# A change to a kernel

A Trainium2 kernel in raw Bass. Each change is traced through the code before it is run; then its result is given, and at the end why.

## The inputs

From the reference program:

~~~python
kernel_name = 'mk_seq_postln_d1_jaxref_r8_557d6e'
~~~

The reference program's inputs, by name, type and shape:

~~~text
L0_attn_x: float32 [8, 512, 128]
L0_attn_Wq: float32 [128, 128]
L0_attn_Wk: float32 [128, 64]
L0_attn_Wv: float32 [128, 64]
L0_attn_Wo: float32 [128, 128]
L0_attn_lambda_q1: float32 [4]
L0_attn_lambda_k1: float32 [4]
L0_attn_lambda_q2: float32 [4]
L0_attn_lambda_k2: float32 [4]
L0_attn_rms_w: float32 [8]
L0_ffn_router_w: float32 [128, 8]
L0_ffn_router_b: float32 [8]
L0_ffn_w1: float32 [8, 128, 1024]
L0_ffn_w2: float32 [8, 512, 128]
~~~

## The kernel

This version passes the check below. Parts that the changes do not touch are left out, as marked.

~~~python
import math
from contextlib import ExitStack
import numpy as np
import concourse.bass as bass
from concourse import mybir
F32 = mybir.dt.float32
BF16 = mybir.dt.bfloat16
U32 = mybir.dt.uint32
I32 = mybir.dt.int32
ALU = mybir.AluOpType
ACT = mybir.ActivationFunctionType
AX = mybir.AxisListType
B, T, E = 8, 512, 128
P = 128
H, KVH = 16, 8
HD = E // H // 2
NI = T // P
# ... lines 18 to 25 left out
Q_PART = [0, 0, 0, 1, 1, 2]
K_PART = [0, 1, 2, 0, 1, 0]
TERMS = len(Q_PART)
L = 64
NB = T // L
KROWS = TERMS * HD
MAXROWS = 3
VW = 2 * HD + 1
SUPER = KVH // 2
NS = B * SUPER
# ... lines 36 to 38 left out
LAG = 2
PHASES = NS + LAG
STEPS = [(0, 1), (2, 3), (3, 2), (4, 5), (5, 4), (6, 7), (7, 6), (8, 8)]
PIECES = [(0, 0, 256), (0, 256, T), (2, 448, T), (1, 64, 288), (1, 288, T), (4, 384, T), (3, 128, T), (5, 192, T),
          (6, 320, T), (7, 256, T)]
# ... lines 44 to 49 stand in the diff
NSLOT = B * T // SLOT + NX - 1
NTILE = B * T // P
PAD = T + SLOT
REGION = B * T + PAD
GROUP_BATCH = [B - 3, B - 2, B - 1]
FULL = [-((NX * (SLOT - 1) - T * (b + 1)) // SLOT) for b in GROUP_BATCH[:2]]
COUNT = [FULL[0], FULL[1] - FULL[0], NSLOT - FULL[1]]
FIRST = [0, FULL[0], FULL[1]]
BLOCKS = B * T // P + NX - 1 - 2 * FULL[1]
SHORT = 2 * COUNT[2] - BLOCKS
PAIRS = COUNT[2] - SHORT
ORDER = list(range(COUNT[2]))
COLUMN = list(range(FIRST[2])) + [FIRST[2] + i for i in ORDER]
WIDE = [2] * FIRST[2] + [2 if i < PAIRS else 1 for i in ORDER]
def before(j, steps):
    return sum(steps(i) for i in range(j))
# ... lines 66 to 71 left out
def outs_before(j, par):
    return before(j, lambda i: 16 * WIDE[i] if i % 2 == par else 0)
SORTED_ROWS = NX * REGION + PAD
RING = 4
WRING = 10
# ... lines 77 to 97 stand in the diff
                    for k in range(steps):
                        yield name, b, k
            else:
                k = (g - SUPER * b - lag) * NU + u - first
                if 0 <= k < steps:
# ... lines 103 to 109 stand in the diff
def uses(g, t):
    found = []
    for slot, name, lag in PAIR_USES:
        if slot == t and 0 <= g - lag < NS and (name, g - lag) not in TAIL_NO:
            found.append((name, g - lag))
    for slot, name, lag in BATCH_USES:
        b = (g - lag) // SUPER
        if slot == t and (g - lag) % SUPER == 0 and 1 <= b < B:
# ... lines 118 to 123 left out
def rings():
    nat, st, nat_out, st_out = {}, {}, 0, 0
    nat_at, st_at = [], []
    for g in range(PHASES):
        for t in range(NC):
            if g < NS:
# ... lines 130 to 133 left out
            if 0 <= g - LAG < NS:
# ... lines 135 to 148 left out
NAT_NO, ST_NO, NAT_OUT, ST_OUT = rings()
NAT_RING, ST_RING = 3, 4
def build(nc, xT, x, wq, wv, wo, lam, rms, router_w, router_b, w12, c_rope, c_sign, c_ident, c_mask, c_tri, c_iota,
          c_rows, c_pad, out):
    with ExitStack() as ctx:
        def sb(name, shape, dt=F32):
            return ctx.enter_context(nc.sbuf_tensor(name, shape, dt))
        def bank(name, width=512):
# ... lines 157 to 167 stand in the diff
        unit_h = bits[:, 1, :].rearrange("p (h m) -> p h m", h=2)
        mask_h, turned_h = (bits[:, 2 + 2 * i:4 + 2 * i, :].rearrange("p h (n t) -> p h n t", n=2) for i in range(2))
        tri = sb("tri", [P, 2, P], BF16)
        iota = sb("iota", [P, 4 * 16 + 2 * NX + NX * NX + 5 * 16 + SLOT // P + 1 + NTILE])
        wq_s = sb("wq_s", [P, 4, P])
        sign = sb("sign", [P, P])
        wv_s = sb("wv_s", [P, KVH * 2 * HD])
        wo_s = sb("wo_s", [P, P])
        wo_n = sb("wo_n", [P, P])
        lam_s = sb("lam_s", [P, 4, HD])
        lam_p = sb("lam_p", [P, 2, HD])
# ... lines 179 to 184 left out
        half = sb("half", [P, NI])
        xt_s = sb("xt_s", [P, T])
        xr = sb("xr", [P, 4, T])
        rot = sb("rot", [P, 2, T])
        rest = sb("rest", [P, 2, T])
        parts = sb("parts", [P, 2, 3, T], BF16)
        v_aug = sb("v_aug", [P, 2, KVH, NB, 32])
        qd = sb("qd", [P, 2, 2, 2, T], BF16)
        kd = sb("kd", [P, 2, 2, 2, T], BF16)
# ... lines 194 to 198 left out
        work = sb("work", [P, NU * T])
        prob = work[:, :].rearrange("p (i r t) -> p i r t", i=NC, r=2)
        ot = sb("ot", [P, T])
# ... lines 202 to 207 left out
        at = sb("at", [P, NI * KVH * 4, 2 * HD])
# ... lines 209 to 225 left out
        BT = [P, NI, NX]
        logit = sb("logit", BT)
        less = sb("less", BT)
        chance = sb("chance", BT)
# ... lines 230 to 279 left out
        xr_flat = xr[:, :, :].rearrange("p i t -> p (i t)")
# ... lines 281 to 292 left out
        banks = [bank(f"bank{i}") for i in range(8)]
        nat_b, st_b, pv_b = banks[0:3], banks[3:7], banks[7]
# ... lines 295 to 297 left out
        s_sign = sem("s_sign")
        s_rope = sem("s_rope")
        s_spread = sem("s_spread")
        s_early = sem("s_early")
        s_rows = sem("s_rows")
        s_const = sem("s_const")
        s_kminus = sem("s_kminus")
        s_xt = sem("s_xt")
        s_xn = sem("s_xn")
        s_half = sem("s_half")
        s_mzero = sem("s_mzero")
        s_vzero = sem("s_vzero")
        s_lam = sem("s_lam")
        s_lexp = sem("s_lexp")
# ... lines 312 to 317 stand in the diff
        s_qd = [sem(f"s_qd{i}") for i in range(SUPER)]
        s_kd = [sem(f"s_kd{i}") for i in range(SUPER)]
        s_nat = sem("s_nat")
        s_nfree = sem("s_nfree")
        s_mt = sem("s_mt")
        s_msp = sem("s_msp")
        s_mw = sem("s_mw")
        s_mrow = [sem(f"s_mrow{i}") for i in range(SUPER)]
        s_st = sem("s_st")
        s_sfree = sem("s_sfree")
# ... lines 328 to 368 left out
        def wait(eng, s, n):
            if not isinstance(n, int) or n > 0:
                eng.wait_ge(s, n)
        def nat_wait(eng, no):
            if no >= NAT_RING:
                eng.wait_ge(s_nfree, NAT_OUT[no - NAT_RING])
        def st_wait(eng, no):
            if no >= ST_RING:
                eng.wait_ge(s_sfree, ST_OUT[no - ST_RING])
        def place(name, n):
            if (name, n) in TAIL_NO:
                return pv_b, s_tail, TAIL_NO[name, n], s_tfree
            if name in FOR_DVE:
                return nat_b[NAT_NO[name, n] % NAT_RING], s_nat, NAT_NO[name, n], s_nfree
            return st_b[ST_NO[name, n] % ST_RING], s_st, ST_NO[name, n], s_sfree
        def emptied(eng, name, n):
            if (name, n) in TAIL_NO:
                eng.wait_ge(s_tfree, TAIL_NO[name, n] + 1)
            elif name in FOR_DVE:
                eng.wait_ge(s_nfree, NAT_OUT[NAT_NO[name, n]])
            else:
                eng.wait_ge(s_sfree, ST_OUT[ST_NO[name, n]])
        def batch_of(g, lag):
            b = (g - lag) // SUPER
            return b if (g - lag) % SUPER == 0 and 0 <= b < B else None
# ... lines 394 to 402 left out
        consts = [(ident[:, :], c_ident), (wo_s[:, :], wo),
                  (lam_s[:, :, :].rearrange("p a d -> p (a d)"), lam.partition_broadcast(P)), (rms_s[:, :], rms),
                  (rw_s[:, :], router_w), (rb_s[:, :], router_b.partition_broadcast(P)),
                  (tri[:, :, :], c_tri), (iota[:, :], c_iota),
                  (row_u[:, :, :].rearrange("p j a -> p (j a)"), c_rows)]
# ... lines 408 to 420 stand in the diff
                write_part(eng, bn, a, part)
        def group_of(s, r):
            return L * (s % SUPER // 2) + L // 2 * r
        def load_rows(eng, dst, s, a, done):
# ... lines 425 to 431 stand in the diff
        def written(a, batches):
            return STORED * batches - (EARLY if a and batches else 0)
        LOADED = 16 * 2
        MAXED = 16 * 2
        @block.sync
        def _(sp):
            def max_out(s):
                wait(sp, s_sfree, ST_OUT[ST_NO["turn_max", s]])
                for j in range(2):
                    sp.dma_start(max_rows[s, :, :, :, j].rearrange("r k v q l -> (r k v) q l"),
                                 mturn[:, L * j:L * j + L]).then_inc(s_mw, 16)
            def max_in(s):
                wait(sp, s_mw, 32 * (s + 1))
                for r in range(2):
                    lo = group_of(s, r) + KROWS
# ... lines 447 to 452 stand in the diff
                    wait(sp, s_st, ST_NO["exp", s - SUPER, NU - 1] + 1)
                for a, dst, done in ((1, kd, s_kd), (0, qd, s_qd)):
                    if s or a:
                        wait(sp, s_written[a], written(a, b + 1))
                        load_rows(sp, dst, s, a, done[q])
            sp.dma_start(bits[:, :, :], c_mask).then_inc(s_bits, 16)
            write_parts(sp, 0, 0)
            write_part(sp, 0, 1, 2)
            sp.wait_ge(s_kminus, 1)
            sp.wait_ge(s_early, EARLY)
            operands(0)
            sp.wait_ge(s_first, 3)
            sp.dma_start(xt_s[:, :], xT[:, 1]).then_inc(s_xt, 16)
            for g in range(PHASES):
                if g == 2:
                    sp.dma_start(x_sorted[NX * REGION:SORTED_ROWS, :], c_pad).then_inc(s_spare, 16)
                if g + 1 < NS:
# ... lines 470 to 475 stand in the diff
                        write_parts(sp, batch_of(g, a - 3), a)
                b = batch_of(g, -2)
                if b and b + 1 < B:
                    wait(sp, s_sfree, ST_OUT[ST_NO["v", b]])
                    sp.dma_start(xt_s[:, :], xT[:, b + 1]).then_inc(s_xt, 16)
                for b in range(B - 1):
                    if g == SUPER * b + (CHAIN_SHORT if b == B - 2 else CHAIN)["wo"][0] + 1:
                        emptied(sp, "wo", b)
                        sp.dma_start(xn[:, :, :], x[(b + 1) * T:(b + 2) * T, :].rearrange("(i p) d -> p i d", p=P))\
                            .then_inc(s_xn, 16)
            def weights(j):
                if j in FIRST:
                    sp.wait_ge(s_es, FIRST.index(j) + 1)
                if j == RING:
                    sp.wait_ge(s_pv, NPV * NS)
                wait(sp, s_y, j - WRING + 1)
                c = COLUMN[j]
                row = sp.value_load(es_i[0:1, c:c + 1], min_val=0, max_val=(NX - 1) * P)
                sp.dma_start(w_slots[j % WRING], w12[bass.ds(row, P), :]).then_inc(s_wg[j % WRING], 16)
            AHEAD = {RING: list(range(RING, FIRST[2])), FIRST[2]: [FIRST[2]]}
            BEHIND, k = {}, FIRST[2] + 1
            for j in range(FIRST[2], NSLOT):
                BEHIND[j] = list(range(k, min(k + 1 + (j - FIRST[2]) % 2, NSLOT, j + WRING)))
# ... lines 499 to 505 stand in the diff
                    sp.wait_ge(s_spare, 16)
                    for e in range(NX):
                        row = sp.value_load(pad_i[0:1, e:e + 1], min_val=0, max_val=SORTED_ROWS - PAD)
                        sp.dma_start(x_sorted[bass.ds(row, PAD), :], c_pad).then_inc(s_padded, 16)
                for k in AHEAD.get(j, []):
                    weights(k)
                if j in FIRST:
                    i = FIRST.index(j)
                    if i == 2:
                        wait(sp, s_padded, 16 * NX)
                    wait(sp, s_base, i + 1)
                    wait(sp, s_scat[i], 16 * NI * (1 if i else GROUP_BATCH[0] + 1))
                if j >= RING:
                    wait(sp, s_ln, ln_before(j - RING) + 1 + WIDE[j - RING])
                c = COLUMN[j]
                row = sp.value_load(base_i[0:1, c:c + 1], min_val=0, max_val=SORTED_ROWS - SLOT)
                sp.dma_start(xs[:, j % RING, 0:WIDE[j], :], x_sorted[bass.ds(row, P * WIDE[j]), :]
                             .rearrange("(a p) d -> p a d", p=P)).then_inc(s_xs[j % RING], 16)
                for k in BEHIND.get(j, []):
                    weights(k)
            for par in range(2):
                sp.wait_ge(s_outs[par], outs_before(NSLOT, par))
        @block.tensor
        def _(pe):
            def nat_bank(s, u):
                return nat_b[NAT_NO["max", s, u] % NAT_RING]
            def st_bank(s, u):
                return st_b[ST_NO["exp", s, u] % ST_RING]
            def mask(bk, lo, h, wide, table, first, step, cols, start):
                for c in range(2):
                    pe.matmul(bk[L * c:L * c + L, :].rearrange("p (n t) -> p n t", t=L)[:, first:first + step * (wide - 1) + 1:step, cols],
                              unit_h[lo:lo + L // 2, h, :], table[lo:lo + L // 2, h, 0:wide, cols],
                              start=start, stop=True, skip_group_check=not start)
            def nat_mask(s, u):
                i = CH[u // 2]
                bk, lo = nat_bank(s, u), group_of(s, u % 2)
                first, step, wide = (NB - 1 - i, i, 2) if 0 < i < NB else (NB - 1, 1, 1)
                mask(bk, lo, 0, wide, mask_h, first, step, slice(0, L), True)
                mask(bk, lo, 1, wide, mask_h, first, step, slice(L // 2, L), False)
            def nat_part(s, u, second):
                i = CH[u // 2]
                bk, lo, wa = nat_bank(s, u), group_of(s, u % 2), L * (NB - i)
                n, cols, keys = (i - 1, slice(wa, T), T - wa) if second else (NB - 1 - i, slice(0, wa), wa)
# ... lines 549 to 553 left out
            def st_mask(s, u):
                i = CH[u // 2]
                bk, lo = st_bank(s, u), group_of(s, 1 - u % 2)
# ... lines 557 to 559 left out
            def st_part(s, u, second):
                i = CH[u // 2]
                bk, lo, wa = st_bank(s, u), group_of(s, 1 - u % 2), L * (NB - i)
                n, cols, queries = (NB - i, slice(wa, T), slice(wa, T)) if second else (i, slice(0, wa), slice(L * i, T))
# ... lines 564 to 569 left out
            def scores(g, u):
                i = CH[u // 2]
                has_nat, has_st = g < NS, 0 <= g - LAG < NS
                if has_nat:
                    if u == 0:
                        wait(pe, s_kd[g % SUPER], LOADED * (g // SUPER + 1))
                        wait(pe, s_qd[g % SUPER], LOADED * (g // SUPER + 1))
                    nat_wait(pe, NAT_NO["max", g, u])
                    nat_mask(g, u)
                if has_st:
                    s = g - LAG
                    if u == 0:
                        wait(pe, s_mrow[s % SUPER], MAXED * (s // SUPER + 1))
                    st_wait(pe, ST_NO["exp", s, u])
                    st_mask(s, u)
                order = [0] if i == 0 else [1] if i == NB else [0, 1] if 2 * i > NB else [1, 0]
                for second in order:
# ... lines 587 to 590 left out
                    if has_st:
                        m = st_part(g - LAG, u, second)
                        if second == order[-1]:
                            m.then_inc(s_st, 1)
            def pv(s, piece):
                kv, vb = 2 * (s % SUPER), (s // SUPER) % 2
                step, lo, hi = PIECES[piece]
                of = STEPS[step]
                wait(pe, s_sfree, ST_OUT[ST_NO["exp", s, 2 * max(of) + 1]])
                if piece == 0:
                    wait(pe, s_ot, s)
                    if s % SUPER == 0 and s:
                        wait(pe, s_sfree, ST_OUT[ST_NO["v", s // SUPER]])
                for v in range(2):
                    pos = of[v]
                    kb = CH[pos] if v == 0 else NB - CH[pos]
                    for r in range(2):
                        t = 2 * v + r
                        back = L * kb if v == 0 else 0
                        m = pe.matmul(pv_b[32 * t:32 * t + 32, lo:hi], v_aug[:, vb, kv + v, kb, :],
# ... lines 611 to 628 stand in the diff
                for i in range(NI):
                    m = pe.matmul(bk[:, L * i:L * i + L], xt_s[:, i * P:(i + 1) * P], wv_s[:, :], start=True, stop=True)
                return m
            def use(name, n):
                bk, done, no, _ = place(name, n)
                if (name, n) in TAIL_NO:
                    wait(pe, s_tfree, no)
                elif name in FOR_DVE:
# ... lines 637 to 639 left out
                if name == "turn_max":
                    wait(pe, s_msp, 4 * (n + 1))
                    m = pe.transpose(bk[0:96, 0:P // 2].bitcast(BF16),
                                     msplit[:, :, :, :].rearrange("p c k q -> p (c k q)"), ident_b[:, :])
                elif name == "turn_ot":
                    wait(pe, s_const, ALL_CONST)
                    wait(pe, s_ot, n + 1)
                    for i in range(NI):
                        m = pe.transpose(bk[:, i * P:(i + 1) * P], ot[:, i * P:(i + 1) * P], ident[:, :])
                elif name == "turn_attn":
                    wait(pe, s_post, 4 * n + 4)
                    for i in range(NI):
                        m = pe.transpose(bk[:, i * P:(i + 1) * P],
                                         dn[:, 16 * i:16 * i + 16, :].rearrange("p n v -> p (n v)"), ident[:, :])
                elif name == "wo":
                    pe.wait_ge(s_won, 1)
                    emptied(pe, "turn_attn", n)
                    for i in range(NI):
                        m = pe.matmul(bk[:, i * P:(i + 1) * P], dt_s[:, i * P:(i + 1) * P], wo_n[:, :],
                                      start=True, stop=True)
                elif name == "turn_x1":
                    wait(pe, s_x1, 4 * n + 4)
                    for i in range(NI):
                        m = pe.transpose(bk[:, i * P:(i + 1) * P], x1_all[:, NI * n + i, 0:E], ident[:, :])
                elif name == "router":
                    emptied(pe, "turn_x1", n)
                    for i in range(NI):
                        m = pe.matmul(bk[:, i * P:(i + 1) * P].rearrange("p (c e) -> p c e", e=NX),
                                      x1t[:, i * P:(i + 1) * P], over(rw_s[:, :], [P, P // NX, NX], 1),
                                      start=True, stop=True)
                elif name == "rank":
                    wait(pe, s_rt, RT_STEPS * n + 8)
                    own = bk[:, 0:NI * NX].rearrange("p (i e) -> p i e", i=NI)
                    pe.matmul(own, tri[:, 0, :], chosen[:, n % 2, :, :], start=True, stop=True)
                    for i in range(NI - 1):
                        shape = [P, NI - 1 - i, NX]
                        m = pe.matmul(own[:, i + 1:NI, :], tri[:, 1, :], over(chosen[:, n % 2, i, :], shape, 1),
                                      start=False, stop=True, skip_group_check=True)
                    if n:
                        m = pe.matmul(own, tri[:, 1, :], over(cnt[:, n, :], [P, NI, NX], 1), start=False, stop=True,
                                      skip_group_check=True)
                    if n in GROUP_BATCH:
                        m = pe.matmul(bk[:, NI * NX:NI * NX + NX], tri[:, 1, :], cnt[:, n + 1, :], start=True, stop=True)
# ... lines 683 to 703 stand in the diff
                for t in range(NC):
                    for u in (2 * t, 2 * t + 1):
# ... lines 706 to 711 stand in the diff
                    if 0 <= g - LAG - 1 < NS:
                        for piece in PV_TAIL_AT.get(t, []):
                            pv(g - LAG - 1, piece)
            def turn_x(j):
                k, n = j // RING, j % RING
                if j == 0:
                    wait(pe, s_sfree, ST_OUT[-1])
                wait(pe, s_xs[n], 16 * (k + 1))
                wait(pe, s_xst, j)
                for a in range(WIDE[j]):
                    m = pe.transpose(banks[4][:, a * P:(a + 1) * P], xs[:, n, a, 0:E], ident[:, :])
                m.then_inc(s_xturn, 1)
            def hidden(j, between=None):
# ... lines 725 to 729 left out
                for f in range(NF):
                    wait(pe, s_u, NF * (j - 1) + f + 1)
                    for h in range(2):
                        m = pe.matmul(banks[f][:, h * SLOT:h * SLOT + P * WIDE[j]],
# ... lines 734 to 738 left out
            def down(j):
# ... lines 740 to 743 left out
                for a in range(WIDE[j]):
                    for f in range(NF):
                        m = pe.matmul(banks[5 + n % 2][:, a * P:(a + 1) * P],
# ... lines 747 to 784 left out
        def _(act):
            nc.scalar.dma_start(spread_s[0:12, :], c_rope).then_inc(s_rope, 16)
            nc.scalar.dma_start(wq_s[:, :, :], wq).then_inc(s_wq, 16)
            nc.scalar.dma_start(sign[:, :], c_sign).then_inc(s_sign, 16)
            nc.scalar.dma_start(wv_s[:, :], wv).then_inc(s_wv, 16)
            def exp(s, u):
                pos, r = u // 2, 1 - u % 2
                no = ST_NO["exp", s, u]
                wait(act, s_st, no + 1)
# ... lines 794 to 796 left out
                nc.scalar.activation(prob[:, pos, r, :], st_b[no % ST_RING][:, :], ACT.Exp,
                                     scale=HD ** -0.5).then_inc(s_sfree, 1)
            def take_v(src, bn, done):
                for j in range(2):
                    for h in range(2):
                        nc.scalar.activation(v_aug[L * j:L * j + L, bn % 2, :, h:NB:2, VW * j:VW * j + 2 * HD],
                                             src[L * h:L * h + L, 0:NI * L]
                                             .rearrange("p (i k v) -> p k i v", k=KVH, v=2 * HD),
                                             ACT.Copy).then_inc(done, 1)
            def take(name, n):
                if name in FOR_DVE:
                    return
                bk, done, no, free = place(name, n)
                wait(act, done, no + 1)
                if name == "v":
                    wait(act, s_pv, NPV * SUPER * (n - 1))
                    take_v(bk, n, s_sfree)
                    return
                if name == "turn_max":
                    wait(act, s_mw, 32 * n)
                    dst, src = mturn[:, :], bk[0:96, 0:P // 2].bitcast(BF16)
                elif name == "turn_ot":
                    q = n % SUPER
                    if q == 0 and n:
                        wait(act, s_post, 4 * (n // SUPER - 1) + 1)
                    dst = on_s[:, :, 2 * q:2 * q + 2, :, :].rearrange("p i k r c -> p i (k r) c")
                    src = bk[:, :].rearrange("p (i t c) -> p i t c", i=NI, t=4)[:, :, :, 0:2 * VW]
                elif name == "turn_attn":
# ... lines 825 to 834 stand in the diff
                    dst, src = x1t[:, :], bk[:, :]
                nc.scalar.activation(dst, src, ACT.Copy).then_inc(free, 1)
            def chances(b):
                wait(act, s_rt, RT_STEPS * b + 2)
                wait(act, s_rt, RT_STEPS * (b - 1) + 9)
                nc.scalar.activation(chance[:, :, :].rearrange("p i e -> p (i e)"),
                                     less[:, :, :].rearrange("p i e -> p (i e)"), ACT.Exp).then_inc(s_rexp, 1)
            def take_ot(s):
                wait(act, s_pv, NPV * (s + 1))
                nc.scalar.activation(ot[:, :], pv_b[:, :], ACT.Copy).then_inc(s_ot, 1)
            def part(a, k):
                if k == 0:
                    wait(act, s_first, a + 1)
# ... lines 848 to 856 stand in the diff
            write_part(act, 0, 1, 1)
            act.wait_ge(s_first, 3)
            act.wait_ge(s_vzero, 3)
            take_v(banks[4], 0, s_vaug)
# ... lines 861 to 863 left out
            for dst, src in consts:
                nc.scalar.dma_start(dst, src).then_inc(s_const, 16)
            nc.scalar.dma_start(xn[:, :, :], x[0:T, :].rearrange("(i p) d -> p i d", p=P)).then_inc(s_xn, 16)
            act.wait_ge(s_lam, 2)
            nc.scalar.activation(lam_d[:, 2:4], lam_d[:, 0:2], ACT.Exp).then_inc(s_lexp, 1)
            for g in range(PHASES):
                for t in range(NC):
                    if t == 2 and 0 <= g - LAG - 1 < NS:
                        take_ot(g - LAG - 1)
                    if 0 <= g - LAG < NS:
# ... lines 874 to 877 left out
                    b = chain_at("chances", g, t)
                    if b is not None:
                        chances(b)
# ... lines 881 to 888 left out
            def take_x(j):
                wait(act, s_xturn, j + 1)
                wait(act, s_h, NF * (j - 1))
                nc.scalar.copy(xst[:, j % 2, 0:P * WIDE[j]], banks[4][:, 0:P * WIDE[j]]).then_inc(s_xst, 1)
            def silu(j):
                for f in range(NF):
                    if (j, f) == (3, 2):
                        normalise(0)
                    if (j, f) == (3, NF - 1):
                        chances(B - 1)
                    wait(act, s_h, NF * j + f + 1)
                    wait(act, s_u, NF * (j - 1) + f + 1)
                    nc.scalar.activation(sa[:, f, 0:P * WIDE[j]], banks[f][:, 0:P * WIDE[j]], ACT.Silu).then_inc(s_silu, 1)
            take_ot(NS - 1)
            take("turn_ot", NS - 1)
# ... lines 904 to 907 left out
            take("turn_attn", B - 1)
            silu(2)
            take_x(3)
            take("turn_x1", B - 1)
# ... lines 912 to 926 left out
        def _(pool):
            pool.memset(half[:, :], -0.5).then_inc(s_half, 1)
            pool.memset(kd[:, :, :, :, :].rearrange("p n v j t -> p (n v j t)").bitcast(F32), MINUS_ONES)\
                .then_inc(s_kminus, 1)
            pool.memset(v_aug[:, :, :, :, :].rearrange("p b k n v -> p (b k n v)"), 0.0).then_inc(s_vzero, 1)
            for j in range(2):
# ... lines 933 to 947 stand in the diff
                    pool.wait_ge(s_early, EARLY)
                if k == 0:
                    m = nc.gpsimd.tensor_copy(parts[:, a, 0, :], rot[:, a, :])
                elif k == 1:
                    m = nc.gpsimd.tensor_tensor(rest[:, a, :], rot[:, a, :], parts[:, a, 0, :], ALU.subtract)
                elif k == 2:
                    m = nc.gpsimd.tensor_copy(parts[:, a, 1, :], rest[:, a, :])
                else:
                    m = nc.gpsimd.tensor_tensor(parts[:, a, 2, :], rest[:, a, :], parts[:, a, 1, :], ALU.subtract)
                m.then_inc(s_split[a], 1)
            def split_max(s):
                src = mt[:, s % 2, :, :, :].rearrange("p r v q -> p r (v q)")
                n = 4 * s
                wait(pool, s_mt, 2 * (s + 1))
                if s:
                    wait(pool, s_sfree, ST_OUT[ST_NO["turn_max", s - 1]])
                nc.gpsimd.tensor_copy(msplit[:, :, 0, :], src).then_inc(s_msp, 1)
                wait(pool, s_msp, n + 1)
                nc.gpsimd.tensor_tensor(mrest[:, :, :], src, msplit[:, :, 0, :], ALU.subtract).then_inc(s_msp, 1)
# ... lines 967 to 974 left out
            def over_total(b):
                emptied(pool, "turn_ot", SUPER * b + SUPER - 1)
# ... lines 977 to 979 left out
                nc.gpsimd.tensor_scalar(low[:, :], values[:, :, 0, 2 * HD], lam_n[:, 0:1], None, ALU.mult)\
                    .then_inc(s_low, 1)
                wait(pool, s_floor, 3 * b)
                nc.gpsimd.tensor_tensor(both[:, :], values[:, :, 0, 2 * HD], values[:, :, 1, 2 * HD], ALU.mult)\
                    .then_inc(s_floor, 1)
                nc.gpsimd.tensor_tensor(heads[:, :, 0, :], values[:, :, 0, 0:2 * HD],
                                        over(values[:, :, 1, 2 * HD], [P, NH, 2 * HD], 2), ALU.mult).then_inc(s_low, 1)
                wait(pool, s_low, 2 * b + 1)
                nc.gpsimd.tensor_tensor(heads[:, :, 1, :], values[:, :, 1, 0:2 * HD],
                                        over(low[:, :], [P, NH, 2 * HD], 2), ALU.mult).then_inc(s_post, 1)
# ... lines 990 to 1022 left out
            def rms_norm(b):
                wait(pool, s_newton, NEWTON * (b + 1))
                wait(pool, s_post, 4 * b + 3)
                if b:
                    wait(pool, s_sfree, ST_OUT[ST_NO["turn_attn", b - 1]])
                nc.gpsimd.tensor_tensor(dn[:, :, :], dif[:, :, :],
                                        rinv[:, :].unsqueeze(2).to_broadcast([P, NH, 2 * HD]), ALU.mult)\
                    .then_inc(s_post, 1)
            def layer_norm(b):
# ... lines 1032 to 1036 left out
                nc.gpsimd.tensor_tensor(rstd[:, :], vare[:, :], half[:, 0:NI], ALU.pow).then_inc(s_rstd, 1)
# ... lines 1038 to 1043 left out
            def sort(b):
# ... lines 1045 to 1049 left out
                    wait(pool, s_padded, 16 * NX)
                for n in range(NI * b, NI * b + NI):
                    nc.gpsimd.indirect_dma_start(out=x_sorted,
                                                 out_offset=bass.IndirectOffsetOnAxis(pos_u[:, n:n + 1], 0),
                                                 in_=x1_all[:, n, :], in_offset=None)\
# ... lines 1055 to 1072 stand in the diff
                            over_total(b)
                        if t == 7:
                            difference(b)
                    b = batch_of(g, 7)
                    if b is not None and t == 1:
# ... lines 1078 to 1082 left out
                    b = chain_at("norm", g, t)
                    if b is not None:
                        layer_norm(b)
                    b = chain_at("sort", g, t)
                    if b is not None:
                        sort(b)
# ... lines 1089 to 1097 left out
            def spread(j):
# ... lines 1099 to 1101 left out
                nc.gpsimd.tensor_tensor(rstd2[:, par, 0:w], var2[:, par, 0:w], half[:, 0:w], ALU.pow).then_inc(s_rs2, 1)
# ... lines 1103 to 1109 left out
            nc.gpsimd.tensor_tensor(rstd[:, :], vare[:, :], half[:, 0:NI], ALU.pow).then_inc(s_rstd, 1)
# ... lines 1111 to 1127 left out
        def _(dve):
# ... lines 1129 to 1133 left out
            def first_rest(a, k):
                wait(dve, s_split[a], 2 * k + 1)
                src, dst = ((banks[a][:, :], rest[:, a, :]), (rest[:, a, :], parts[:, a, 2, :]))[k]
                V.tensor_tensor(dst, src, parts[:, a, k, :], ALU.subtract).then_inc(s_split[a], 1)
            dve.wait_ge(s_xt, 16)
            for a in range(2):
                for n in (2 * a, 2 * a + 1):
                    dve.wait_ge(s_spread, n + 1)
                    V.tensor_tensor(xr[:, ROPE_ORDER[n], :], xt_s[:, :], banks[ROPE_BANK[n]][:, :], ALU.mult)\
                        .then_inc(s_xr, 1)
                if a == 0:
                    dve.wait_ge(s_sign, 16)
                    dve.wait_ge(s_wq, 16)
                V.tensor_tensor(wq_s[:, 2 * a + 1, :], wq_s[:, 2 * a + 1, :], sign[:, :], ALU.mult)\
                    .then_inc(s_sign, 1)
# ... lines 1149 to 1192 left out
            def take(name, n):
                if name not in FOR_DVE:
                    return
                bk, done, no, free = place(name, n)
# ... lines 1197 to 1206 left out
                else:
                    if n in GROUP_BATCH:
                        V.tensor_copy(total[:, n - GROUP_BATCH[0], :], bk[:, NI * NX:NI * NX + NX]).then_inc(s_total, 1)
                    V.tensor_tensor(coded[:, :, :], bk[:, 0:NI * NX].rearrange("p (i e) -> p i e", i=NI),
                                    over(io_region, BT, 1), ALU.add).then_inc(free, 1)
            def stats(b, k):
# ... lines 1213 to 1221 left out
            def choose(b, k):
# ... lines 1223 to 1245 left out
            def chance_of(b, k):
                wait(dve, s_rt, RT_STEPS * b + 8 + k)
                if k == 0:
                    wait(dve, s_rexp, b + 1)
                    V.tensor_reduce(rsum[:, :], chance[:, :, :], AX.X, ALU.add).then_inc(s_rt, 1)
# ... lines 1251 to 1382 left out
            def last_difference():
# ... lines 1384 to 1387 left out
                V.scalar_tensor_tensor(heads[:, :, 1, :], values[:, :, 1, 0:2 * HD], lam_n[:, 0:1],
                                       over(values[:, :, 0, 2 * HD], per_head, 2), ALU.mult, ALU.mult).then_inc(s_post, 1)
# ... lines 1390 to 1433 left out
            def take_x(j):
                wait(dve, s_xturn, j + 1)
                wait(dve, s_h, NF * (j - 1))
                V.tensor_copy(xst[:, j % 2, 0:P * WIDE[j]], banks[4][:, 0:P * WIDE[j]]).then_inc(s_xst, 1)
# ... lines 1438 to 1467 left out
            def gate(j, blocks=range(NF), turn_next=True):
                for f in blocks:
# ... lines 1470 to 1474 left out
                    cols = P * WIDE[j]
# ... lines 1476 to 1492 left out
            take("router", b7)
            for k in range(JOBS["choose"][2]):
                choose(b7, k)
            gate(3, (0, 1, 2))
            take_x(4)
            take("rank", b7)
            for k in range(JOBS["chance"][2]):
                chance_of(b7, k)
            for k in range(JOBS["place"][2]):
# ... lines 1502 to 1521 left out
def kernel(L0_attn_x, L0_attn_Wq, L0_attn_Wk, L0_attn_Wv, L0_attn_Wo, L0_attn_lambda_q1, L0_attn_lambda_k1,
           L0_attn_lambda_q2, L0_attn_lambda_k2, L0_attn_rms_w, L0_ffn_router_w, L0_ffn_router_b, L0_ffn_w1,
           L0_ffn_w2):
    import ml_dtypes
    import concourse.bacc as bacc
# ... lines 1527 to 1533 stand in the diff
    q_swap = (((2 * kv + r) * 2 + j) * HD + (d ^ 2)).ravel()
    k_col = ((kv * 2 + j) * HD + d).ravel()
    k_swap = ((kv * 2 + j) * HD + (d ^ 2)).ravel()
    Wq, Wk, w2 = np.asarray(L0_attn_Wq), np.asarray(L0_attn_Wk), np.asarray(L0_ffn_w2)
    inv_freq = 1.0 / 10000.0 ** (np.arange(0, HD, 2, dtype=f) / HD)
    freqs = np.outer(np.arange(T, dtype=f), inv_freq)
    cos, sin = np.cos(freqs).astype(f).T, np.sin(freqs).astype(f).T
    rope = np.stack([cos[0], sin[0], cos[1], sin[1]])
# ... lines 1542 to 1549 stand in the diff
    pair = np.where(k16 < PAIRS, k16, PAIRS + (k16 - PAIRS) // 2)
    half = np.where(k16 < PAIRS, 0, (k16 - PAIRS) % 2)
    index = np.concatenate([pair, np.where(k16 < PAIRS - 1, NX, COUNT[2] - 1 - k16)])
    two = np.concatenate([(k16 + 1) * SLOT - P + 0.5, k16 * SLOT + 0.5])
    iota = np.concatenate([(k16 + 1) * SLOT - 0.5, k16 * SLOT + 0.5, k16, k16 * SLOT, NX - np.arange(NX),
                           np.arange(NX) * REGION, upto, two, index, half * P + pair * SLOT]).astype(f)
    lanes = np.arange(P)[:, None] + P * np.arange(SLOT // P)[None, :]
    rows = np.arange(B * T, dtype=f).reshape(NTILE, P).T
    iota = np.concatenate([np.broadcast_to(iota, (P, iota.size)), lanes.astype(f), np.arange(P, dtype=f)[:, None],
                           rows], 1)
    spare = B * T + (np.arange(NSLOT)[None, :, None] * SLOT + lanes[:, None, :]).reshape(P, -1)
    row = np.arange(P)[:, None, None, None] % (L // 2) + L // 2 * np.arange(2)[None, :, None, None]
    col = np.broadcast_to(np.arange(L), (P, 2, 2, L))
    unit = (row[:, :, 0] == np.arange(L)).astype(f).reshape(P, 1, P)
    causal, turned = (np.where(m, MASKED, 0.0).reshape(P, 2, P) for m in (col > row, row > col))
    arrays = {
        "xT": x.T.reshape(P, B, T), "x": x, "wq": np.stack([Wq[:, q_col], Wq[:, q_swap], Wk[:, k_col], Wk[:, k_swap]], 1),
        "wv": np.asarray(L0_attn_Wv), "wo": np.asarray(L0_attn_Wo),
        "lam": np.concatenate([np.asarray(a) for a in (L0_attn_lambda_q1, L0_attn_lambda_k1, L0_attn_lambda_q2,
# ... lines 1569 to 1571 left out
        "w12": np.concatenate([np.asarray(L0_ffn_w1), w2.reshape(NX, NF, P, E).transpose(0, 2, 1, 3)
                               .reshape(NX, P, NF * E)], 2).reshape(NX * P, 3 * FFN),
        "c_rope": np.concatenate([np.concatenate([high, middle, low]), to_rows], 1),
        "c_sign": np.broadcast_to(sign, (P, P)).astype(f), "c_ident": np.eye(P, dtype=f),
        "c_mask": np.concatenate([np.eye(P)[:, None], unit, causal, turned], 1).astype(ml_dtypes.bfloat16),
        "c_tri": np.stack([before, np.ones((P, P), f)], 1).astype(ml_dtypes.bfloat16), "c_iota": iota,
        "c_rows": spare.astype(np.uint32),
# ... lines 1579 to 1582 left out
    args = [nc.dram_tensor(k, v.shape, mybir.dt.from_np(v.dtype), kind="ExternalInput").ap()
# ... lines 1584 to 1588 left out
~~~

## The check

Each version is built for the chip and then run in the instruction-level simulator with its race detector on. The run must end, and the outputs must be finite and agree with the reference within bounds. A version can fail by a data race, a semaphore race, a deadlock, NaN or inf, wrong values, a read of memory that it has not written, or a refusal by the build. The simulator fills memory that was never written with NaN and refuses most reads of bytes that still belong to an earlier tile. The race detector takes semaphore waits and drains, with what follows from them, as order. Queue order serves between TensorE's matmuls and transposes, except in the row-tile case below; on another engine it does not order a compute instruction's write after an earlier compute instruction's read, whatever the distance. It also counts as data races, when nothing orders them, two engines on one PSUM bank and 32-partition quadrant, reads included; two matmuls from different row tiles of one tiling mode into one bank and quadrant; and two Pool instructions in which different Q7 cores both read or both write the same 16 partitions, the cores being counted from each operand's start partition. A wait on an engine's compute instruction covers its earlier compute instructions. Most reads of SBUF or PSUM bytes last written under another tensor's name are refused, padding included.

## Change 1, to the kernel above

~~~diff
--- before.py
+++ after.py
@@ -44,6 +44,8 @@
 PV_AT = {3: [0], 5: [1, 2], 6: [3], 7: [4, 5], 8: [6]}
 PV_TAIL_AT = {0: [7], 1: [8, 9]}
 NPV = len(PIECES)
+WARM_WAIT = 46
+WARM = [[3, 3, 0, 3, 3, 3, 3, 3, 5], [3, 3, 0, 3, 3, 3, 3, 3, 3], [3, 3, 1]]
 NEWTON = 15
 FLOOR = 2 * HD * RMS_EPS
 SLOT = 256
@@ -77,21 +79,24 @@
 LAST = NSLOT - 2
 XW = E + 2
 PAIR_USES = [(2, "turn_max", 1), (4, "turn_ot", 3)]
-BATCH_USES = [(6, "q", -4), (8, "q2", -4), (2, "k", -3), (6, "k2", -3), (2, "v", -2)]
+BATCH_USES = [(2, "q", -4), (2, "k", -3), (2, "v", -2)]
 FOR_DVE = ("wo", "router", "rank")
-CHAIN = {"turn_attn": (8, 8), "wo": (9, 8), "norm": (10, 3), "turn_x1": (10, 8), "router": (11, 2),
-         "chances": (11, 6), "rank": (12, 2), "sort": (12, 6)}
+CHAIN = {"turn_attn": (8, 6), "wo": (9, 6), "norm": (10, 1), "turn_x1": (10, 6), "router": (11, 2),
+         "chances": (11, 6), "rank": (12, 1), "sort": (12, 3)}
 CHAIN_SHORT = {"turn_attn": (8, 2), "wo": (8, 4), "norm": (8, 5), "turn_x1": (9, 1), "router": (9, 3),
                "chances": (9, 4), "rank": (9, 6), "sort": (9, 7)}
 CHAIN_USES = ["turn_attn", "wo", "turn_x1", "router", "rank"]
 TAIL = [("turn_ot", NS - 1)] + [(name, B - 1) for name in CHAIN_USES]
 TAIL_NO = {use: n for n, use in enumerate(TAIL)}
-JOBS = {"guess": (7, 8, 3), "stats": (9, 17, 6), "choose": (11, 6, 8), "chance": (12, 0, 2),
-        "place": (12, 8, 3)}
+CHAIN_GROUP = {**CHAIN, "rank": (12, 2), "sort": (12, 6)}
+JOBS = {"guess": (7, 8, 3), "stats": (9, 14, 6), "choose": (11, 6, 8), "chance": (12, 0, 2),
+        "place": (12, 4, 3)}
 JOBS_SHORT = {"stats": (8, 9), "choose": (9, 7), "chance": (9, 12), "place": (9, 13)}
 def jobs_at(g, u):
     for b in range(B - 1):
         for name, (lag, first, steps) in JOBS.items():
+            if b == B - 3 and name == "place":
+                first = 8
             if b == B - 2 and name in JOBS_SHORT:
                 lag, first = JOBS_SHORT[name]
                 if (SUPER * b + lag, first) == (g, u):
@@ -103,7 +108,7 @@
                     yield name, b, k
 def chain_at(name, g, t):
     for b in range(B - 1):
-        lag, slot = (CHAIN_SHORT if b == B - 2 else CHAIN)[name]
+        lag, slot = {B - 3: CHAIN_GROUP, B - 2: CHAIN_SHORT}.get(b, CHAIN)[name]
         if (SUPER * b + lag, slot) == (g, t):
             return b
     return None
@@ -157,11 +162,11 @@
             return ctx.enter_context(nc.psum_tensor(name, [P, width], F32))
         def sem(name):
             return ctx.enter_context(nc.semaphore(name))
-        qk_parts = nc.dram_tensor("qk_parts", (B, 2, 2, SUPER * 2, TERMS, HD // 2, 4, T), BF16).ap()
+        qk_parts = nc.dram_tensor("qk_parts", (B, 2, TERMS, HD // 2, 2, SUPER * 2, 4, T), BF16).ap()
         max_rows = nc.dram_tensor("max_rows", (NS, 2, 3, 2, 2, NB, L), BF16).ap()
         x_sorted = nc.dram_tensor("x_sorted", (SORTED_ROWS, XW), F32).ap()
-        rope = sb("rope", [P, 4, T])
-        spread_s = sb("spread_s", [P, T + 4 * P], BF16)
+        rope = sb("rope", [P, 2, T])
+        spread_s = sb("spread_s", [P, T + 6 * P], BF16)
         ident = sb("ident", [P, P])
         bits = sb("bits", [P, 6, P], BF16)
         ident_b = bits[:, 0, :]
@@ -312,6 +317,8 @@
         s_won = sem("s_won")
         s_first = sem("s_first")
         s_xr = sem("s_xr")
+        s_swap = sem("s_swap")
+        s_rot = sem("s_rot")
         s_split = [sem("s_split_q"), sem("s_split_k")]
         s_written = [sem("s_written_q"), sem("s_written_k")]
         s_vaug = sem("s_vaug")
@@ -408,13 +415,14 @@
         ALL_CONST = 16 * len(consts)
         TERMS_OF = [sorted(enumerate(parts_of), key=lambda of: of[1]) for parts_of in (Q_PART, K_PART)]
         PART_DONE = [1, 3, 4]
-        ROPE_ORDER, ROPE_BANK = [0, 2, 1, 3], [2, 3, 5, 6]
-        HALF = [slice(0, T // 2), slice(T // 2, T)]
+        ROPE_ORDER, ROPE_BANK = [0, 2, 1, 3], [2, 3, 5, 6, 7, 4]
+        def rotated(bn, a):
+            return 6 * (bn - 1) + 3 * a
         def write_part(eng, bn, a, only, done=None):
             wait(eng, s_split[a], 4 * bn + PART_DONE[only])
             for term, part in TERMS_OF[a]:
                 if part == only:
-                    eng.dma_start(qk_parts[bn, a, :, :, term].rearrange("f x d w t -> (f x) (d w) t"),
+                    eng.dma_start(qk_parts[bn, a, term].rearrange("d f x w t -> (d f x w) t"),
                                   parts[:, a, part, :]).then_inc(done or s_written[a], 16)
         def write_parts(eng, bn, a):
             for part in range(len(PART_DONE)):
@@ -425,7 +433,7 @@
             for r in range(2):
                 lo = group_of(s, r)
                 eng.dma_start(dst[lo:lo + KROWS, s % 2].rearrange("p v j t -> p (v j t)"),
-                              qk_parts[s // SUPER, a, :, 2 * (s % SUPER) + r].rearrange("f m d w t -> (m d) f (w t)"))\
+                              qk_parts[s // SUPER, a, :, :, :, 2 * (s % SUPER) + r].rearrange("m d f w t -> (m d f) (w t)"))\
                     .then_inc(done, 16)
         STORED = 16 * TERMS
         EARLY = 16 * K_PART.count(0)
@@ -447,6 +455,11 @@
                     sp.dma_start(qd[lo:lo + MAXROWS, s % 2].rearrange("p v j t -> p (v j t)"),
                                  max_rows[s, r].rearrange("k v j q l -> k (v j q l)")).then_inc(s_mrow[s % SUPER], 16)
             sp.dma_start(xt_s[:, :], xT[:, 0]).then_inc(s_xt, 16)
+            def swap(bn, a):
+                wait(sp, s_sfree, ST_OUT[ST_NO["qk"[a], bn]])
+                for half in range(2):
+                    lo, other = P // 2 * half, P // 2 * (1 - half)
+                    sp.dma_start(xr[lo:lo + P // 2, 2 * a + 1, :], rot[other:other + P // 2, a, :]).then_inc(s_swap, 16)
             def operands(s):
                 b, q = s // SUPER, s % SUPER
                 if s >= SUPER:
@@ -470,6 +483,10 @@
                     operands(g + 1)
                 if 0 <= g - 1 < NS:
                     max_out(g - 1)
+                for a in range(2):
+                    if batch_of(g, a - 4):
+                        swap(batch_of(g, a - 4), a)
+                if 0 <= g - 1 < NS:
                     max_in(g - 1)
                 for a in range(2):
                     if batch_of(g, a - 3):
@@ -499,7 +516,7 @@
                 k += len(BEHIND[j])
             for j in range(RING):
                 weights(j)
-            wait(sp, s_st, ST_NO["k2", B - 1] + 1)
+            wait(sp, s_rot, rotated(B, 0))
             for j in range(NSLOT):
                 if j == RING:
                     sp.wait_ge(s_pad, 1)
@@ -611,18 +628,16 @@
                                       prob[:, pos, r, lo - back:hi - back],
                                       start=piece == 0, stop=True, skip_group_check=True)
                 m.then_inc(s_pv, 1)
-            def project(a, bk, cols, first=False):
-                if first:
-                    wait(pe, s_xr, 2)
+            def project_first(a, bk):
+                wait(pe, s_xr, 2)
                 for c in range(4):
-                    lo, f = 32 * c, c // 2
-                    pe.matmul(bk[lo:lo + 32, cols], wq_s[:, 2 * a, lo:lo + 32], xr[:, 2 * f, cols], start=True, stop=False)
-                if first:
-                    wait(pe, s_xr, 4)
-                    wait(pe, s_sign, 16 + a + 1)
+                    lo, f = 32 * c, c % 2
+                    pe.matmul(bk[lo:lo + 32, :], wq_s[:, 2 * a, lo:lo + 32], xr[:, 2 * f, :], start=True, stop=False)
+                wait(pe, s_xr, 4)
+                wait(pe, s_sign, 16 + a + 1)
                 for c in range(4):
-                    lo, f = 32 * c, c // 2
-                    m = pe.matmul(bk[lo:lo + 32, cols], wq_s[:, 2 * a + 1, lo:lo + 32], xr[:, 2 * f + 1, cols], start=False,
+                    lo, f = 32 * c, c % 2
+                    m = pe.matmul(bk[lo:lo + 32, :], wq_s[:, 2 * a + 1, lo:lo + 32], xr[:, 2 * f + 1, :], start=False,
                                   stop=True)
                 return m
             def project_v(bk):
@@ -683,21 +698,25 @@
                 elif name == "v":
                     m = project_v(bk)
                 else:
-                    wait(pe, s_xr, 4 * (n + 1))
-                    m = project("qk".index(name[0]), bk, HALF[len(name) - 1])
+                    wait(pe, s_xt, 16 * (n + 1))
+                    m = pe.matmul(bk[:, :], wq_s[:, 2 * "qk".index(name), :], xt_s[:, :], start=True, stop=True)
                 m.then_inc(done, 1)
+            def warm(n):
+                for _ in range(n):
+                    pe.matmul(pv_b[:, :], ident_b, bits[:, 2:6, :].rearrange("p h t -> p (h t)"), start=True, stop=True)
             pe.wait_ge(s_rope, 16)
-            for n, i in enumerate(ROPE_ORDER):
+            for n, i in enumerate(ROPE_ORDER + [4, 5]):
                 pe.matmul(banks[ROPE_BANK[n]][:, :], spread_s[0:12, T + P * i:T + P * i + P], spread_s[0:12, 0:T],
                           start=True, stop=True).then_inc(s_spread, 1)
             pe.wait_ge(s_wq, 16)
             for a in range(2):
-                project(a, banks[a], slice(0, T), True).then_inc(s_first, 1)
+                project_first(a, banks[a]).then_inc(s_first, 1)
             pe.wait_ge(s_wv, 16)
+            pe.wait_ge(s_rows, 2)
             project_v(banks[4]).then_inc(s_first, 1)
             pe.wait_ge(s_bits, 16)
+            warm(WARM_WAIT)
             pe.wait_ge(s_vaug, 4)
-            pe.wait_ge(s_rows, 4)
             for a in range(2):
                 pe.wait_ge(s_split[a], 2)
             for g in range(PHASES):
@@ -706,6 +725,8 @@
                         scores(g, u)
                     for name, n in uses(g, t):
                         use(name, n)
+                    if g < len(WARM):
+                        warm(sum(WARM[g][t:t + 1]))
                     if 0 <= g - LAG < NS:
                         for piece in PV_AT.get(t, []):
                             pv(g - LAG, piece)
@@ -825,10 +846,10 @@
                     if n:
                         emptied(act, "wo", n - 1)
                     dst, src = dt_s[:, :], bk[:, :]
-                elif name[0] in "qk":
-                    a, cols = "qk".index(name[0]), HALF[len(name) - 1]
+                elif name in "qk":
+                    a = "qk".index(name)
                     wait(act, s_split[a], 4 * n)
-                    dst, src = rot[:, a, cols], bk[:, cols]
+                    dst, src = rot[:, a, :], bk[:, :]
                 else:
                     if n:
                         emptied(act, "router", n - 1)
@@ -848,9 +869,9 @@
                 wait(act, s_split[a], 2 * k)
                 nc.scalar.activation(parts[:, a, k, :], (banks[a][:, :], rest[:, a, :])[k], ACT.Copy)\
                     .then_inc(s_split[a], 1)
-            for n, i in enumerate(ROPE_ORDER):
-                wait(act, s_xr, n + 1)
-                nc.scalar.activation(rope[:, i, :], banks[ROPE_BANK[n]][:, :], ACT.Copy).then_inc(s_rows, 1)
+            for i in range(2):
+                wait(act, s_spread, 4 + i + 1)
+                nc.scalar.activation(rope[:, i, :], banks[ROPE_BANK[4 + i]][:, :], ACT.Copy).then_inc(s_rows, 1)
             for a in range(2):
                 for k in range(2):
                     part(a, k)
@@ -933,15 +954,18 @@
                 pool.wait_ge(s_vzero, j + 1)
                 pool.memset(v_aug[L * j:L * j + L, :, :, :, VW * j + 2 * HD:VW * j + VW]
                             .rearrange("p b k n v -> p (b k n) v"), 1.0).then_inc(s_vzero, 1)
-            def turn(bn, i):
-                wait(pool, s_xt, 16 * (bn + 1))
-                if i == 0 and bn > 1:
-                    wait(pool, s_st, ST_NO["k2", bn - 1] + 1)
-                nc.gpsimd.tensor_tensor(xr[:, i, :], xt_s[:, :], rope[:, i, :], ALU.mult).then_inc(s_xr, 1)
+            def rotate(bn, a):
+                n = rotated(bn, a)
+                wait(pool, s_sfree, ST_OUT[ST_NO["qk"[a], bn]])
+                nc.gpsimd.tensor_tensor(xr[:, 2 * a, :], rot[:, a, :], rope[:, 0, :], ALU.mult).then_inc(s_rot, 1)
+                wait(pool, s_swap, 32 * (2 * (bn - 1) + a + 1))
+                nc.gpsimd.tensor_tensor(xr[:, 2 * a + 1, :], xr[:, 2 * a + 1, :], rope[:, 1, :], ALU.mult).then_inc(s_rot, 1)
+                wait(pool, s_rot, n + 2)
+                nc.gpsimd.tensor_tensor(rot[:, a, :], xr[:, 2 * a, :], xr[:, 2 * a + 1, :], ALU.add).then_inc(s_rot, 1)
             def split(bn, a, k):
                 wait(pool, s_split[a], 4 * bn + k)
                 if k == 0:
-                    wait(pool, s_sfree, ST_OUT[ST_NO[("q2", "k2")[a], bn]])
+                    wait(pool, s_rot, rotated(bn, a) + 3)
                 if k != 1:
                     wait(pool, s_written[a], written(a, bn))
                 if a and k == 0 and bn == 1:
@@ -1055,18 +1079,21 @@
                         .then_inc(s_scat[max(0, b - GROUP_BATCH[0])], 16)
             pool.wait_ge(s_vzero, 3)
             write_part(pool, 0, 1, 0, s_early)
-            pool.wait_ge(s_rows, 4)
+            pool.wait_ge(s_rows, 2)
             for g in range(PHASES):
                 for t in range(NC):
                     if t == 0 and 0 <= g - 1 < NS:
                         split_max(g - 1)
-                    for a in range(2):
-                        b = batch_of(g, a - 3)
-                        if b and t < 4:
-                            split(b, a, t)
                     b = batch_of(g, -4)
+                    if b and t == 4:
+                        rotate(b, 0)
+                    b = batch_of(g, -3)
                     if b and t < 4:
-                        turn(b, t)
+                        split(b, 0, t)
+                    if b and t == 4:
+                        rotate(b, 1)
+                    if b and t > 4:
+                        split(b, 1, t - 5)
                     b = batch_of(g, 6)
                     if b is not None:
                         if t == 6:
@@ -1527,7 +1554,7 @@
     from concourse.bass_utils import run_bass_kernel_spmd
     f = np.float32
     x = np.ascontiguousarray(L0_attn_x).reshape(B * T, E)
-    f2, su, r, d2, v, j = np.meshgrid(range(2), range(SUPER), range(2), range(HD // 2), range(2), range(2), indexing="ij")
+    d2, f2, su, r, v, j = np.meshgrid(range(HD // 2), range(2), range(SUPER), range(2), range(2), range(2), indexing="ij")
     kv = 2 * su + v
     d = 2 * d2 + f2
     q_col = (((2 * kv + r) * 2 + j) * HD + d).ravel()
@@ -1542,8 +1569,9 @@
     high = rope.astype(ml_dtypes.bfloat16)
     middle = (rope - high.astype(f)).astype(ml_dtypes.bfloat16)
     low = (rope - high.astype(f) - middle.astype(f)).astype(ml_dtypes.bfloat16)
-    to_rows = np.repeat(np.tile(np.eye(4), (3, 1)), P, 1).astype(ml_dtypes.bfloat16)
     sign = np.where(d.ravel() < 2, 1, -1)[None, :]
+    own = [(np.arange(4)[:, None] == 2 * f2.ravel()[None, :] + k) * (sign if k else 1) for k in range(2)]
+    to_rows = np.tile(np.concatenate([np.repeat(np.eye(4), P, 1)] + own, 1), (3, 1)).astype(ml_dtypes.bfloat16)
     before = (np.arange(P)[:, None] < np.arange(P)[None, :]).astype(f)
     k16 = np.arange(16)
     upto = (np.arange(NX)[None, :] <= np.arange(NX)[:, None]).ravel()
~~~

### Trace

1. Hunks in order.
- WARM tables: counts of filler matmuls on `pv_b` (bank 7).
- Uses: "q", "k", "v" each at slot 2 at lags -4, -3, -2; "q2" and "k2" go. CHAIN and JOBS slots move earlier; batch B-3 keeps its old rank, sort and place slots.
- `qk_parts` becomes (B, 2, TERMS, 2, 2, 8, 4, T); `rope` has 2 rows; `spread_s` has T+6P columns.
- New semaphores `s_swap`, `s_rot`; `ROPE_BANK` gains banks 7 and 4.
- `write_part` and `load_rows` patterns change. SP gains `swap`, and `max_in` moves after it. The SP wait on "k2" becomes `s_rot`.
- PE: `project_first`, a single matmul for q/k, `warm`, moved `s_rows` wait. ACT: whole-bank `rot` copy and two rope copies. Pool: `rotate` replaces `turn`. Host: a new column order and `own`.

2. Layout. The meshgrid order is d2, f2, su, r, v, j, so row = 64·d2 + 32·f2 + 8·su + 4·r + 2·v + j. `qk_parts[bn, a, term]` is (d 2, f 2, x 8, w 4, T), flattened to 128 rows with x = 2·su+r and w = 2·v+j, which agrees. The load `qk_parts[.., a, :, :, :, 2q+r]` is (m 6, d 2, f 2, w 4, T), giving 24 rows by 4T. KROWS = 6·4 = 24 and the destination row is v j t = 4T. Strides of m, d, f are 4, 2, 1 times 32T, so they merge. K and Q share the order, as before: m, d, f.

3. Rotation values. Row c = 2·d2+f2 in blocks of 32, so `f = c % 2` picks the frequency. `d ^ 2` flips d2 only, which is a shift of 64 partitions; `swap` writes xr[0:64] from rot[64:128] and back. `own[0]` selects rope rows 0 or 2 (cos of f2), and `own[1]` rows 1 or 3 (sin) times `sign`, defined one line above. The old form multiplied the swapped weights by that same sign, so x·cos + swapped·sin·sign is the same number. `to_rows` is 12 by 6P, and `spread_s[0:12]` holds T + 6P: index 5 ends at T+6P exactly.

4. Startup banks. PE writes banks 2, 3, 5, 6, 7, 4 with `s_spread` 1..6. DVE reads 2, 3, 5, 6 after 1..4; ACT reads 7 at 5 and 4 at 6. Those are different banks, so no collision. Does `project_v(banks[4])` overwrite bank 4 while ACT reads? `pe.wait_ge(s_rows, 2)` stands in front of it. `warm` on bank 7 follows the same wait. Does dropping `s_rows >= 4` leave banks 2, 3, 5, 6 open for the main loop? DVE's reads increment `s_xr`, and `wait(pe, s_xr, 4)` in `project_first` covers all four.

5. Warm against pv. `warm` uses `start=True` on all of bank 7, reading `bits` after `s_bits`. The mask array has 1+1+2+2 = 6 blocks, so all six are written. WARM[2] covers t = 0, 1, 2 of g = 2; the first `pv(0, 0)` comes at g = 2, t = 3 and begins with `start=piece == 0`. That clears bits over the bank in each quadrant, as the Trainium skill's PSUM page says for `first_mm`, so later pieces overwrite and add as before. Both use all 128 rows, and ACT's first `take_ot` is at g = 3.

6. xt_s. The q matmul waits `s_xt` 16(n+1). The reload for b+1 waits for "v" of b; PE runs q at 4b-4, k at 4b-3, v at 4b-2, so v's completion covers the earlier reads. Pool no longer reads xt_s. Batch 1's load follows `s_first` 3, after DVE's products.

7. rot and xr hazards, batch 1, a = 0. ACT writes rot[0] after `s_split[0] >= 4`. SP and Pool both wait for that `s_sfree`. Pool writes xr[0]; SP's two DMAs read rot and write xr[1]; Pool waits `s_swap` 32, multiplies in place, waits `s_rot` 2, writes rot, reaching 3. The add overwrites rot only after the swap has read it. `split` waits `rotated + 3` = 3. For a = 1, n = 3: waits 64, 5 and 6. Batch 2, a = 0: n = 6, swap count 32·3 = 96.
Can batch 2's swap hit xr[1] while Pool still reads batch 1? ACT's "q" of batch 2 waits `s_split[0]` 8, the fourth split, which Pool runs after that rotate. PE's startup read of xr precedes its q matmul in the queue, so the same `s_sfree` covers it.

8. Is `s_swap` met by mixed increments? The DMA page warns about two DMAs in flight on one semaphore. swap(b, 0) is issued in SP phase 4b-4, swap(b, 1) in 4b-3. Before the latter, `max_out(4b-4)` waits for turn_max(4b-4), which needs Pool's `split_max(4b-4)` at phase 4b-3, t = 0. Pool's rotate(b, 0) is at phase 4b-4, t = 4, so its `s_swap` wait has already passed. For b = 1 this is `max_out(0)` at g = 1. From (b, 1) to (b+1, 0) lie three phases of the same chain. The placement between `max_out` and `max_in` supplies the order.

9. Deadlock. At g = 0, SP issues operands(1), then waits for q of batch 1 at slot 2; PE and ACT need nothing later from SP there. In phase g the delayed `max_in(g-1)` feeds exp of g-1 in phase g+1, while ACT in phase g needs rows of g-2, loaded a phase before. Pool's rotate(b, 1) at t = 4 follows k at slot 2; split(b, 1, 0..3) falls at t = 5..8, and write_parts for k comes in phase 4b-2. Operands(4b) come at 4b-1. No cycle appears.

10. Tail: `rotated(B, 0)` = 42, and seven batches give 7·6 = 42 increments, the last being rotate(7, 1)'s add. So loads over xr's bytes follow every read of it. Lines 281 to 292, which show the aliases, are left out.

11. Chain shifts. wo at t = 6 and stats from u = 14 (t = 7) for six steps, ending at u = 1 of lag 10; norm is at t = 1. Choose ends at u = 13 of lag 11, rank comes at (12, 1), place at u = 4..6, sort at t = 3. `CHAIN_SHORT` with `JOBS_SHORT` already uses gaps as small (wo t = 4, stats u = 9). Batch 5 keeps rank 2, place 8, sort 6. turn_attn at t = 6 waits `s_post` 4n+4; Pool's rms_norm call is left out, though its printed waits need no PE work beyond that slot. xn's reload still follows wo's `emptied`.

12. Leftovers: `name in "qk"` is false for "turn_x1"; `half` in `swap` is local; no printed line still waits on "q2", "k2" or `s_xr` above 4. `rope` shrinks by 4 KiB and `spread_s` grows by 512 B.

13. Nothing printed fails. The riskiest new access is SP's swap DMA into xr with its shared `s_swap`, closed by `wait(sp, s_sfree, ST_OUT[ST_NO["turn_max", s]])` in `max_out` for the count and by `wait(pool, s_swap, 32 * (2 * (bn - 1) + a + 1))` for the data. The remaining doubt is the left-out job placement and aliases. The forecast is a pass.

Verdict before the run: it passes the check (chance of passing: 82 in 100).

### Result

The version passed the check. It also gave the right result on a Trainium2 chip.

## Why change 1 passed

A near version produced NaN or inf:

~~~text
NonfiniteError: at has 6336 nonfinite elements, 9.66796875%
~~~

From that version to this one:

~~~diff
--- before.py
+++ after.py
@@ -46,5 +46,5 @@
 NPV = len(PIECES)
 WARM_WAIT = 46
-WARM = [[3, 3, 0, 3, 3, 3, 3, 3, 5], [3, 3, 0, 3, 3, 3, 3, 3, 3], [2, 2, 1, 2, 2, 0, 1, 0, 0]]
+WARM = [[3, 3, 0, 3, 3, 3, 3, 3, 5], [3, 3, 0, 3, 3, 3, 3, 3, 3], [3, 3, 1]]
 NEWTON = 15
 FLOOR = 2 * HD * RMS_EPS
@@ -89,4 +89,5 @@
 TAIL = [("turn_ot", NS - 1)] + [(name, B - 1) for name in CHAIN_USES]
 TAIL_NO = {use: n for n, use in enumerate(TAIL)}
+CHAIN_GROUP = {**CHAIN, "rank": (12, 2), "sort": (12, 6)}
 JOBS = {"guess": (7, 8, 3), "stats": (9, 14, 6), "choose": (11, 6, 8), "chance": (12, 0, 2),
         "place": (12, 4, 3)}
@@ -95,4 +96,6 @@
     for b in range(B - 1):
         for name, (lag, first, steps) in JOBS.items():
+            if b == B - 3 and name == "place":
+                first = 8
             if b == B - 2 and name in JOBS_SHORT:
                 lag, first = JOBS_SHORT[name]
@@ -106,5 +109,5 @@
 def chain_at(name, g, t):
     for b in range(B - 1):
-        lag, slot = (CHAIN_SHORT if b == B - 2 else CHAIN)[name]
+        lag, slot = {B - 3: CHAIN_GROUP, B - 2: CHAIN_SHORT}.get(b, CHAIN)[name]
         if (SUPER * b + lag, slot) == (g, t):
             return b
@@ -724,5 +727,5 @@
                         use(name, n)
                     if g < len(WARM):
-                        warm(WARM[g][t])
+                        warm(sum(WARM[g][t:t + 1]))
                     if 0 <= g - LAG < NS:
                         for piece in PV_AT.get(t, []):
~~~

The easiest place to break was bank 7, which the filler matmuls share with the attention accumulation. `warm` writes all 512 columns of `pv_b` with `start=True`, while in `pv` the flag `start=piece == 0` is true for piece 0 alone.

The kept row `[3, 3, 1]` stops filler at t = 2 of g = 2. `PV_AT` puts piece 0 at t = 3, and within a slot `warm` is issued before `pv`, so piece 0 clears the bits last and later pieces overwrite or add correctly. `warm(sum(WARM[g][t:t + 1]))` only lets the short row be indexed.

The near row `[2, 2, 1, 2, 2, 0, 1, 0, 0]` also ran filler at t = 3 (harmless, before piece 0), two at t = 4 and one at t = 6. Those at t = 4 erased piece 0. The one at t = 6 then erased pieces 1 and 2 too, and left the mask blocks as the sum that pieces 3 onward added to. The message names `at`, with 6336 nonfinite elements; its percentage makes that 6336 of 65536, half of the printed tile of 128 x 128 x 8. That `at` takes its nonfinite values from these mask values, by way of the attention output, is likely; the lines in between are left out.

The rule is the PSUM skill page's: `first_mm` clears the bits and overwrites, and a later matmul adds where the bit is set. PE queue order makes the damage certain, with no race to report.

The trace in hindsight. The forecast was right. Step 5 decided it: WARM[2] covers t = 0, 1, 2 and `pv(0, 0)` comes at g = 2, t = 3, which is exactly the limit the near row crosses. Recounted and agreeing: swap counts 32, 64 and 96, `s_rot` 3 and 6, the tail value 42, and the row strides 4, 2, 1 times 32T. Step 13 ranked the swap DMA as riskiest, although the near version broke at step 5's place. Step 10 rested on unseen aliases and step 11 on an unseen call of `rms_norm`; the pass settles both for the checker, and the chip run gave the right result.

To carry over. When filler matmuls with `start=True` that write all partitions and columns of a PSUM bank are added on a bank that also holds an accumulation group, list by slot every filler issued between the group's first matmul and its readout; there must be none.
